# A change to a kernel

A Trainium2 kernel in raw Bass. Each change is traced through the code before it is run; then its result is given, and at the end why.

## The inputs

The reference program's inputs, by name, type and shape:

~~~text
x: float32 [3125, 256]
src: int32 [50000]
dst: int32 [50000]
edge_attr_64: float32 [50000, 64]
edge_weight: float32 [50000]
L0_gnn_W: float32 [256, 256]
L0_gnn_att_src: float32 [8, 32]
L0_gnn_att_dst: float32 [8, 32]
L0_gnn_bias: float32 [256]
L0_gnn_ln_w: float32 [256]
L0_gnn_ln_b: float32 [256]
L0_ffn_router_w: float32 [8, 256]
L0_ffn_w1: float32 [8, 256, 256]
L0_ffn_b1: float32 [8, 256]
L0_ffn_w2: float32 [8, 256, 256]
L0_ffn_b2: float32 [8, 256]
L1_gnn_W1: float32 [256, 576]
L1_gnn_b1: float32 [256]
L1_gnn_W2: float32 [256, 256]
L1_gnn_b2: float32 [256]
L1_gnn_W_ih: float32 [768, 256]
L1_gnn_b_ih: float32 [768]
L1_gnn_W_hh: float32 [768, 256]
L1_gnn_b_hh: float32 [768]
L1_ffn_router_w: float32 [32, 256]
L1_ffn_router_b: float32 [32]
L1_ffn_W1: float32 [32, 256, 64]
L1_ffn_b1: float32 [32, 64]
L1_ffn_W2: float32 [32, 64, 256]
L1_ffn_b2: float32 [32, 256]
L2_gnn_weight: float32 [256, 256]
L2_gnn_bias: float32 [256]
L2_ffn_Wr: float32 [256, 8]
L2_ffn_br: float32 [8]
L2_ffn_W1: float32 [8, 256, 256]
L2_ffn_b1: float32 [8, 256]
L2_ffn_g1: float32 [8, 256]
L2_ffn_be1: float32 [8, 256]
L2_ffn_m1: float32 [8, 256]
L2_ffn_v1: float32 [8, 256]
L2_ffn_W2: float32 [8, 256, 256]
L2_ffn_b2: float32 [8, 256]
L2_ffn_g2: float32 [8, 256]
L2_ffn_be2: float32 [8, 256]
L2_ffn_m2: float32 [8, 256]
L2_ffn_v2: float32 [8, 256]
L2_ffn_Wo: float32 [8, 256, 256]
L2_ffn_bo: float32 [8, 256]
L3_gnn_c1_w1: float32 [256, 256]
L3_gnn_c1_b1: float32 [256]
L3_gnn_c1_w2: float32 [256, 256]
L3_gnn_c1_b2: float32 [256]
L3_gnn_c1_g: float32 [256]
L3_gnn_c1_b: float32 [256]
L3_gnn_bn1_g: float32 [256]
L3_gnn_bn1_b: float32 [256]
L3_gnn_c2_w1: float32 [256, 256]
L3_gnn_c2_b1: float32 [256]
L3_gnn_c2_w2: float32 [256, 256]
L3_gnn_c2_b2: float32 [256]
L3_gnn_c2_g: float32 [256]
L3_gnn_c2_b: float32 [256]
L3_gnn_bn2_g: float32 [256]
L3_gnn_bn2_b: float32 [256]
L3_ffn_gate_w: float32 [256, 16]
L3_ffn_gate_b: float32 [16]
L3_ffn_w1: float32 [16, 256, 512]
L3_ffn_b1: float32 [16, 512]
L3_ffn_w2: float32 [16, 512, 256]
L3_ffn_b2: float32 [16, 256]
L3_ffn_gamma: float32 [256]
L3_ffn_beta: float32 [256]
~~~

## The kernel

This version passes the check below. Parts that the changes do not touch are left out, as marked.

~~~python
from contextlib import ExitStack, contextmanager
import concourse.bass as bass
from concourse import mybir
F32 = mybir.dt.float32
I32 = mybir.dt.int32
BF16 = mybir.dt.bfloat16
ALU = mybir.AluOpType
ACT = mybir.ActivationFunctionType
AX = mybir.AxisListType.X
N, D, E = 3125, 256, 50000
P = 125
NB = N // P
K = D // 128
EC = E // P
NT = (E + NB * 127) // 128 + 1
NT += -NT % 32
SLOTS = NT * 128
G = 8
GROUPS = NT // G
# ... lines 20 to 30 left out
class Chain:
    def __init__(self, eng, sem, base=0):
        self.eng, self.sem, self.base, self.n = eng, sem, base, 0
        self.meanwhile = None
    def step(self, ins):
        ins.then_inc(self.sem, 1)
        self.n += 1
    def sync(self):
        self.eng.wait_ge(self.sem, self.base + self.n)
    def link(self, ins):
        self.step(ins)
        if self.meanwhile:
            self.meanwhile()
        self.sync()
    def loop(self, i, per):
        body = Chain(self.eng, self.sem, self.base + self.n + i * per)
        body.per = per
# ... lines 48 to 59 left out
def phase(nc, name):
    with nc.cleanup_on_exit(), ExitStack() as ctx:
        def sb(what, shape, dt=F32):
            return ctx.enter_context(nc.sbuf_tensor(f"{name}_{what}", shape, dt))
# ... lines 64 to 74 left out
def move_rows(eng, to, from_, sem):
    eng.dma_start(to[SPLIT:P], from_[SPLIT:P]).then_inc(sem, 16)
    eng.dma_start(to[0:SPLIT], from_[0:SPLIT]).then_inc(sem, 16)
LEAD = 5
def move_rows_behind(eng, to, from_, sem, made):
    for t in range(0, NB, LEAD):
        eng.wait_ge(made, t + LEAD)
        move_rows(eng, to[:, t:t + LEAD], from_[:, t:t + LEAD], sem)
# ... lines 83 to 105 left out
EW = 2 + D
PADS = SLOTS - E
PADC = -(-PADS // P)
SC = EC + PADC
SG = 4
AHEAD = 3 * SG
# ... lines 112 to 133 left out
def pad_lanes(c):
    return min(P, PADS - c * P)
class Ranking:
    def __init__(self, S, sb, sem, name, bank, addr, blk):
        self.name, self.bank, self.addr, self.blk = name, bank, addr, blk
        self.key = sb(f"{name}_key", [P, EC])
        self.counted, self.based, self.step = sem(f"{name}_counted"), sem(f"{name}_based"), sem(f"{name}_step")
        self.ge = S.acc[:].rearrange("p t c -> p (t c)").bitcast(BF16)[:, 0:(NB + 1) * EC]\
            .rearrange("p (b e) -> p b e", e=EC)
        self.onehot = S.xn[:].rearrange("p t c -> p (t c)").bitcast(BF16)[:, 0:NB * EC]\
            .rearrange("p (b e) -> p b e", e=EC)
        h = (NB + 1) // 2
        first = S.xT[0:P].rearrange("p k n -> p (k n)")[:, 0:h * EC].rearrange("p (b e) -> p b e", e=EC)
        second = S.acc[:].rearrange("p t c -> p (t c)")[:, 0:(NB - h) * EC].rearrange("p (b e) -> p b e", e=EC)
# ... lines 148 to 153 left out
    def dve(self, dve, S, T, meanwhile=None):
        ch = Chain(dve, self.step)
# ... lines 156 to 158 left out
        for b in range(1, NB):
            ch.step(dve.tensor_scalar(ge[:, b, :], self.key[:], float(P * b), None, ALU.is_ge))
# ... lines 161 to 167 left out
        for b0, b1, cum in self.cum:
            ch.step(dve.tensor_copy(T.count[:, b0:b1], cum[:, :, EC - 1]))
# ... lines 170 to 181 left out
        ch.link(dve.tensor_scalar(T.base[:], T.start[0:P], 128.0, -1.0, ALU.mult, ALU.add))
        ch.step(dve.tensor_tensor_scan(T.pads_upto[:], T.one_t[:, 0:NB], T.free[:], 0.0, ALU.mult, ALU.add))
        ch.link(dve.tensor_tensor(T.base[:], T.base[:], S.ps[0:P, self.bank, 32:32 + NB], ALU.add))
        ch.link(dve.tensor_tensor(T.pads_upto[:], T.pads_upto[:], T.free[:], ALU.subtract))
        for b0, b1, cum in self.cum:
            for b in range(b0, b1):
                ch.step(dve.scalar_tensor_tensor(cum[:, b - b0, :], cum[:, b - b0, :], T.base[:, b:b + 1],
# ... lines 189 to 193 left out
        for n, (b0, b1, cum) in enumerate(self.cum):
            ch.step(dve.tensor_reduce(T.pos[:, n, 0:EC], cum.rearrange("p b e -> p e b"), AX, ALU.add))
        ch.step(dve.tensor_reduce(T.pos[:, 0, EC:SC], T.pad_terms[:].rearrange("p b e -> p e b"), AX, ALU.add))
        ch.sync()
        pos = T.pos[:, 0, :]
        ch.step(dve.tensor_tensor(pos[:, 0:EC], pos[:, 0:EC], T.pos[:, 1, 0:EC], ALU.add))
        ch.link(dve.tensor_tensor(pos[:, EC:SC], pos[:, EC:SC], T.pad_no[:], ALU.add))
        ch.link(dve.tensor_copy(T.hi_i[:], pos))
        ch.link(dve.tensor_scalar(T.hi_i[:], T.hi_i[:], 7, None, ALU.arith_shift_right))
# ... lines 203 to 209 stand in the diff
        ch.link(dve.tensor_scalar(self.blk[:], T.iota_t[:], T.start[:, 1:2], None, ALU.is_ge))
        for b in range(2, NB):
            ch.link(dve.scalar_tensor_tensor(self.blk[:], T.iota_t[:], T.start[:, b:b + 1], self.blk[:],
                                             ALU.is_ge, ALU.add))
        ch.link(dve.tensor_copy(S.blk[self.name][:], self.blk[0:1, :]))
class EdgeScatter:
# ... lines 216 to 223 stand in the diff
        self.groups, self.columns = 0, 0
    def load(self, sp, columns):
        view = self.S.edge_rows.rearrange("(p t) w -> p t w", p=P)
        for k in range(self.groups, self.groups + columns // SG):
# ... lines 228 to 234 stand in the diff
            k, m = c // SG, c % SG
            r = k % self.RING
            if m == 0:
                pool.wait_ge(self.loaded[r], ROWS_IN * (k // self.RING + 1))
                pool.sem_inc(self.go, 1)
            pool.indirect_dma_start(
                out=self.S.records["src"],
                out_offset=bass.IndirectOffsetOnAxis(ap=self.addr[:, c:c + 1], axis=0),
                in_=self.stage[:, r, m, :], in_offset=None).then_inc(self.scattered[r], 16)
        self.columns += columns
    def rest(self):
        return EC - self.columns
    def unloaded(self):
# ... lines 248 to 254 stand in the diff
                in_=self.pad[0:n, :], in_offset=None).then_inc(self.pads_out, 16)
        for r in range(self.RING):
            pool.wait_ge(self.scattered[r], 16 * SG * len(range(r, EC // SG, self.RING)))
        pool.wait_ge(self.pads_out, 16 * PADC)
class Tables:
    pass
def front(nc, S, A, scatter, gat):
    place, ntiles = place_vectors()
    S.column = {name: tile * 128 + at for name, (tile, at, _) in place.items()}
    AGROUPS = EC // AG
    node, most = gat.node, gat.most
    with phase(nc, "front") as (sb, sem):
        vec = sb("vec", [128, ntiles, 128])
        turned, loads, jobs, stores = turning(nc, S, A, sb, TURNED)
        vec_zero, consts, pads_set = sem("vec_zero"), sem("consts"), sem("pads_set")
        keys_in, loaded, blocks_turned, blocks_copied, stored = (
            sem(x) for x in ("keys_in", "loaded", "blocks_turned", "blocks_copied", "stored"))
# ... lines 272 to 277 left out
            loads.append((vec[at:at + rows, tile, :], src))
        T = Tables()
        T.one_t, T.ones_p, T.before = sb("one_t", [128, EC]), sb("ones_p", [P, 128]), sb("before", [P, P])
        T.iota_t, T.pad_no = sb("iota_t", [128, NT]), sb("pad_no", [P, PADC])
        T.count, T.total, T.free = sb("count", [P, NB]), sb("total", [128, NB]), sb("free", [128, NB])
        T.tiles_i, T.tiles = sb("tiles_i", [128, NB], I32), sb("tiles", [128, NB])
# ... lines 284 to 295 stand in the diff
            sem(x) for x in ("keys_ready", "staged", "scattered", "back_in", "taken"))
        attr, attr_t = sb("attr", [P, AR, AG, ED]), sb("attr_t", [ED, 2, AG, P])
        ring = sb("edge_ring", [P, ER, AG, EW])
        attr_in = [sem(f"attr_in{r}") for r in range(AR)]
        rows_stored = [sem(f"edge_rows_stored{r}") for r in range(ER)]
        attr_turned, attr_out, edge_product, edge_out = (
# ... lines 302 to 312 left out
        with nc.Block() as block:
            @block.sync
            def _(sp):
                sp.dma_start(key_i[:, 0], A["dst"].rearrange("(p t) -> p t", p=P)).then_inc(keys_in, 16)
                sp.dma_start(key_i[:, 1], A["src"].rearrange("(p t) -> p t", p=P)).then_inc(keys_in, 16)
                sp.dma_start(weight[:], A["edge_weight"].rearrange("(p t) -> p t", p=P)).then_inc(keys_in, 16)
# ... lines 319 to 321 left out
                for g in range(AR):
                    move_rows(sp, attr[:, g], attributes[:, g * AG:(g + 1) * AG, :], attr_in[g])
                move_rows(sp, S.x, A["x"].rearrange("(t p) d -> p t d", p=P), x_in)
# ... lines 325 to 333 left out
                for g in range(AGROUPS):
                    if g + AR < AGROUPS:
                        sp.wait_ge(attr_turned, g + 1)
                        move_rows(sp, attr[:, g % AR], attributes[:, (g + AR) * AG:(g + AR + 1) * AG, :],
                                  attr_in[g % AR])
                    sp.wait_ge(edge_out, 3 * (g + 1))
                    move_rows(sp, out[:, g * AG:(g + 1) * AG, :], ring[:, g % ER], rows_stored[g % ER])
                sp.wait_ge(blocks_copied, len(jobs))
                for to, from_ in stores:
                    sp.dma_start(to, from_).then_inc(stored, 16)
                sp.wait_ge(evacuated, NB)
# ... lines 345 to 351 stand in the diff
                for r in range(ER):
                    sp.wait_ge(rows_stored[r], ROWS_IN * len(range(r, AGROUPS, ER)))
            @block.gpsimd
            def _(pool):
                pool.memset(T.before[:], 1.0).then_inc(consts, 1)
                pool.memset(S.ident[:], 0.0).then_inc(consts, 1)
                pool.memset(S.ident_b[:], 0.0).then_inc(consts, 1)
                pool.iota(T.pad_no[:], pattern=[[P, PADC]], base=0, channel_multiplier=1,
                          allow_small_or_imprecise_dtypes=True).then_inc(consts, 1)
                pool.iota(T.iota_t[:], pattern=[[1, NT]], base=0, channel_multiplier=0,
# ... lines 362 to 368 stand in the diff
                                   base=0, pattern=[[-1, 128]], channel_multiplier=1).then_inc(consts, 1)
                pool.affine_select(out=S.ident_b[:], in_=S.ident_b[:], compare_op=ALU.not_equal, fill=1.0,
                                   base=0, pattern=[[-1, 128]], channel_multiplier=1).then_inc(consts, 1)
                pool.memset(vec[:], 0.0).then_inc(vec_zero, 1)
                pool.memset(pad[:], 0.0).then_inc(pads_set, 1)
                pool.memset(scatter.pad[:], 0.0).then_inc(pads_set, 1)
                pool.wait_ge(pads_set, 2)
                pool.memset(pad[:, 1:2], PAD_KEY).then_inc(pads_set, 1)
                pool.memset(scatter.pad[:, 0:1], PAD_KEY).then_inc(pads_set, 1)
                pool.wait_ge(pads_set, 4)
# ... lines 379 to 392 stand in the diff
                    if j >= 4:
                        pe.wait_ge(blocks_copied, j - 3)
                    pe.transpose(S.ps[0:cols, j % 4, 0:rows], from_, S.ident[0:rows, 0:rows])\
                        .then_inc(blocks_turned, 1)
                src.pe(pe, S, T)
# ... lines 398 to 437 left out
                        ins.then_inc(product, 1)
            @block.scalar
            def _(act):
                for j, (_, to, rows, cols) in enumerate(jobs):
                    act.wait_ge(blocks_turned, j + 1)
# ... lines 443 to 449 stand in the diff
                            act.wait_ge(edge_product, 2 * (g - 1))
                        act.wait_ge(attr_turned, g + 1)
                        act.copy(attr_t[:, g % 2], S.ps[0:ED, g % 2, 0:AG * P].rearrange("c (t e) -> c t e", e=P))\
                           .then_inc(attr_out, 1)
                    if g >= 1:
# ... lines 455 to 458 left out
                        act.copy(ring[:, h % ER, :, 0:2], stage[:, at, 0:2]).then_inc(edge_out, 1)
                        for t in range(0, AG, 2):
                            act.wait_ge(edge_product, 2 * h + t // 2 + 1)
                            act.copy(ring[:, h % ER, t:t + 2, 2:EW],
# ... lines 463 to 471 left out
                        act.wait_ge(product, t + 1)
                        act.copy(S.acc[:, t, 0:D].rearrange("p (c h) -> p h c", h=HEADS),
                                 S.ps[0:P, 3 + t % 3, 0:D].rearrange("p (h c) -> p h c", h=HEADS)).then_inc(evacuated, 1)
            @block.vector
            def _(dve):
# ... lines 477 to 486 stand in the diff
                    keys.link(dve.tensor_copy(stage[:, :, 2], weight[:]))
                dst.dve(dve, S, T, records)
                dve.sem_inc(staged, 1)
                dst.blocks(dve, S, T)
                ln = Chain(dve, ln_step)
# ... lines 492 to 522 left out
                dve.wait_ge(back_in, 16)
                dve.tensor_copy(S.end["dst"][:], back[:, :, 0]).then_inc(taken, 1)
                dve.tensor_copy(S.edge_w[:], back[:, :, 2]).then_inc(taken, 1)
                dve.scalar_tensor_tensor(S.local["dst"][:], dst.blk[:], -float(P), back[:, :, 1],
                                         ALU.mult, ALU.add).then_inc(taken, 1)
                dve.wait_ge(taken, 3)
def layer_norm(nc, S, name, turn=True, early_stats=None, on_sync=None, on_scalar=None):
# ... lines 530 to 575 left out
def inverse_root(ch, dve, S, src, eps, var, root, inv, var_ready, root_ready, n=1):
# ... lines 577 to 584 left out
class Group:
# ... lines 586 to 593 left out
    def since(self, back):
        assert isinstance(self.n, int) or self.least >= back
        return self.least >= back
    def tile_since(self, t, back):
        assert isinstance(self.n, int) or self.least * G + t >= back
        return self.least * G + t >= back
def pipeline(eng, *stages, groups=GROUPS, written_out=False):
    def step(i, g):
        for lag, stage in stages:
            n = U * i + (g - lag)
            if not isinstance(i, int):
                stage(Group(n, (g - lag) % U, i + (g - lag) // U, 2 * U + g - lag))
            elif 0 <= n < groups:
                stage(Group(n, n % U, n // U, n))
# ... lines 608 to 616 left out
def gather_groups(pool, ends, table, rows, free, gathered, go, after=None):
    for n in range(GROUPS):
# ... lines 619 to 621 left out
        for t in range(G):
            pool.indirect_dma_start(
                out=rows[:, n % U, t, :], out_offset=None, in_=table,
                in_offset=bass.IndirectOffsetOnAxis(ap=ends[:, n * G + t:n * G + t + 1], axis=0))\
# ... lines 626 to 630 left out
def one_hots(dve, S, q, onehot, local, selected):
    dve.tensor_tensor(onehot[:, q.slot % onehot.shape[1]], bc_mid(S.iota[:, 0:P], G), bc(local[:, q.tiles()], P),
# ... lines 633 to 635 left out
def accumulate(dve, S, q, ids, width, banks, summed, added, tiles=range(G)):
# ... lines 637 to 643 left out
def turn(pe, S, q, bank, onehot_b, selected, turned, turned_out, banks=2):
# ... lines 645 to 651 left out
def widen(act, S, q, bank, onehot_b, onehot, onehot_t, turned, turned_out, banks=2):
# ... lines 653 to 657 left out
class BlockIds:
    def __init__(self, nc, eng, blk, first=0, count=G):
        self.nc, self.engine, self.blk, self.first, self.count = nc, eng.engine, blk, first, count
    def of(self, q, t):
        if t == 0:
            _, self.values = self.nc.values_load_multi_w_load_instructions(
                self.blk[0:1, bass.ds(q.n * G + self.first, self.count)], engines=[self.engine], min_val=0, max_val=NB - 1,
# ... lines 665 to 677 left out
def gat(nc, S, A, tables, edges):
    ends, local, blk = S.end["dst"], S.local["dst"], S.blk["dst"]
    NEG = -float(2 ** 100)
# ... lines 681 to 683 left out
    with phase(nc, "gat") as (sb, sem):
# ... lines 685 to 687 left out
        ch = Chain(None, dve_step)
# ... lines 689 to 696 left out
        with nc.Block() as block, ExitStack() as ctx:
            def mb(what, shape, dt=F32):
                return ctx.enter_context(nc.sbuf_tensor(f"gat_{what}", shape, dt))
# ... lines 700 to 711 left out
            def _(sp):
# ... lines 713 to 715 left out
                move_rows(sp, own_rows, h_rows[:, 0:NB - 1], own_in)
                move_rows(sp, own_last, h_rows[:, NB - 1], own_in)
                sp.wait_ge(own_in, 2 * ROWS_IN)
            @block.gpsimd
            def _(pool):
                gather_groups(pool, ends, S.rows, rows, summed, gathered, go, lambda: edges.scatter(pool, 4))
            @block.vector
            def _(dve):
                early, late, sums = (BlockIds(nc, dve, blk, *x) for x in ((0, H), (H, H), (0, G)))
# ... lines 725 to 732 left out
                def select(q):
# ... lines 734 to 737 left out
                    one_hots(dve, S, q, onehot_b, local, selected)
                def greatest(half, ids):
                    def stage(q):
# ... lines 741 to 755 left out
                    return stage
# ... lines 757 to 783 left out
                def add_up(tiles):
                    def stage(q):
# ... lines 786 to 800 left out
                    return stage
# ... lines 802 to 805 left out
            def _(act):
                def evacuate(tiles):
                    def stage(q):
# ... lines 809 to 853 left out
            def _(pe):
                ids = BlockIds(nc, pe, blk)
                pe.wait_ge(tables_ready, 1)
                def spread_tile(t):
                    def stage(q):
# ... lines 859 to 873 left out
                def sum_of(t):
                    def stage(q):
# ... lines 876 to 968 left out
def expert_weights(nc, S, A, name, n, rule, weights, bias, comb, comb_t, b2=None, target=None, base=None,
                   picked=None, edges=None, early=None, onto=None, on_sync=None, on_scalar=None):
    with phase(nc, name) as (sb, sem):
# ... lines 972 to 977 left out
        ring = comb_t.shape[1] // P if comb_t is not None else 0
# ... lines 979 to 984 left out
        loaded, product, exp_ready, exp_done, combined, turned, emptied, biased, added = (
            sem(x) for x in ("loaded", "product", "exp_ready", "exp_done", "combined", "turned", "emptied",
                             "biased", "added"))
# ... lines 988 to 992 left out
        with nc.Block() as block:
# ... lines 994 to 1046 left out
            def _(dve):
# ... lines 1048 to 1069 left out
                if rule != "soft":
# ... lines 1071 to 1088 left out
                    ids = bc_mid(S.iota[0:P, 0:n], NB)
# ... lines 1090 to 1097 left out
                if base is not None and not isinstance(base, str):
                    ch.link(dve.tensor_tensor(target, target, base, ALU.add))
                if b2 is not None:
                    for t in range(NB):
# ... lines 1102 to 1105 left out
                        elif base is not None:
# ... lines 1107 to 1112 left out
def experts(nc, S, name, steps, w_first, w_second, w_last, F, act_first, act_second, comb, target,
            masked=None, edges=None, stats=None, b2=None):
    KF = F // 128
    deep = w_second is not None
    BANKS = 2 if (deep or masked is not None) else 4
    with phase(nc, name) as (sb, sem):
# ... lines 1119 to 1122 left out
        consts = sb("consts", [128, 2, len(act_first.tables) + len(act_second.tables if deep else ()), KF])
# ... lines 1124 to 1126 left out
        loaded = [sem(f"weights_loaded{h}") for h in range(2)]
# ... lines 1128 to 1141 left out
        with nc.Block() as block:
            if edges:
                @block.gpsimd
                def _(pool):
                    edges.scatter(pool, edges.rest())
                    edges.finish(pool)
            @block.sync
            def _(sp):
                def biases():
                    move_rows(sp, b2_s.rearrange("p e d -> p (e d)"), row(b2.rearrange("e d -> (e d)")), b2_in)
# ... lines 1152 to 1155 left out
                for e in range(steps if edges else 0):
# ... lines 1157 to 1163 left out
                    if e >= 1:
                        columns = edges.unloaded() // (steps - e)
                        edges.load(sp, columns - columns % SG if e + 1 < steps else edges.unloaded())
# ... lines 1167 to 1252 left out
            def _(act):
                def layer(i, j, src_sem, out_sem, out, bank0, fn, n0, free_after):
                    h, c = items[j]
                    at, width = cols(c)
                    for f in range(KF):
# ... lines 1258 to 1261 left out
                        mine = [consts[:, h, n0 + n, f:f + 1] for n in range(len(fn.tables))]
# ... lines 1263 to 1271 left out
                def fetch(i, h):
# ... lines 1273 to 1277 left out
                    for n, (table, at) in enumerate(tables):
                        src = table[:, bass.ds(e * KF + at, KF)] if later(i) else table[:, at + e * KF:at + (e + 1) * KF]
                        ins = act.copy(consts[:, h, n, :], src)
# ... lines 1281 to 1295 left out
            def _(dve):
# ... lines 1297 to 1303 left out
                for i in peeled(dve, PER):
                    for j in range(NI + (1 if masked is not None else 0)):
# ... lines 1306 to 1312 left out
                        for t in chunk_blocks(c):
                            m = h * NB + t
                            src, dst = S.ps[0:P, 4 + m % 4, 0:D], target[:, t, 0:D]
# ... lines 1316 to 1319 left out
                            dve.scalar_tensor_tensor(dst, bias, gate, dst, ALU.mult, ALU.add).then_inc(based, 1)
                            dve.wait_ge(last, i * 2 * NB + m + 1)
                            dve.wait_ge(based, i * 2 * NB + m + 1)
                            dve.scalar_tensor_tensor(dst, src, gate, dst, ALU.mult, ALU.add).then_inc(added, 1)
# ... lines 1324 to 1339 left out
def ffn0(nc, S, A, edges):
    with phase(nc, "ffn0") as (sb, sem):
        comb = sb("comb", [P, NB, 8])
        expert_weights(nc, S, A, "route0", 8, "top2", S.turned["L0_ffn_router_w"], None, comb, None,
                       target=S.x[:], base=S.xn[:], edges=edges)
# ... lines 1345 to 1356 left out
def mpnn(nc, S, A):
    ends, local, blk = S.end["src"], S.local["src"], S.blk["src"]
    w1t = S.turned["L1_gnn_W1"]
    with phase(nc, "mpnn") as (sb, sem):
        own = sb("own", [P, NB, 3, D], BF16)
        loaded, product, split, out_own, out_other, stored, back_in, taken = (
            sem(x) for x in ("loaded", "product", "split", "out_own", "out_other", "stored", "back_in", "taken"))
        with nc.Block() as block, ExitStack() as ctx:
            w1 = ctx.enter_context(nc.sbuf_tensor("mpnn_w1", [128, 2, K, D], F32))
            b1 = ctx.enter_context(nc.sbuf_tensor("mpnn_b1", [P, D], F32))
            whole = ctx.enter_context(nc.sbuf_tensor("mpnn_whole", [P, 3, D], F32))
            back = ctx.enter_context(nc.sbuf_tensor("mpnn_back", [128, NT, 2], F32))
            @block.sync
            def _(sp):
                for j in range(2):
# ... lines 1372 to 1378 stand in the diff
                sp.wait_ge(back_in, 16)
                sp.wait_ge(stored, NB // LEAD * ROWS_IN)
            @block.tensor
            def _(pe):
                pe.wait_ge(loaded, 48)
# ... lines 1384 to 1398 left out
            def _(dve):
# ... lines 1400 to 1411 left out
                dve.wait_ge(back_in, 16)
                dve.tensor_copy(ends[:], back[:, :, 1]).then_inc(taken, 1)
                dve.scalar_tensor_tensor(local[:], local[:], -float(P), back[:, :, 0],
# ... lines 1415 to 1420 left out
                             "rectified", "summed", "added", "ready"))
        with nc.Block() as block, ExitStack() as ctx:
            def mb(what, shape, dt=F32):
                return ctx.enter_context(nc.sbuf_tensor(f"mpnn_{what}", shape, dt))
            rows = mb("rows", [128, U, G, D + 1])
# ... lines 1426 to 1432 stand in the diff
                def load(q):
                    for half in range(2):
                        if q.since(1):
                            sp.wait_ge(joined, 2 * q.n - 1 + half)
                        tiles = bass.ds(q.n * G + half * (G // 2), G // 2)
                        sp.dma_start(edge[:, half], view[:, tiles, 2:EW]).then_inc(edges_in[half], 16)
# ... lines 1439 to 1443 left out
            def _(dve):
                ids = BlockIds(nc, dve, blk)
# ... lines 1446 to 1448 left out
                def select(q):
                    if q.since(2):
                        dve.wait_ge(widened, q.n - 1)
                    one_hots(dve, S, q, onehot_b, local, selected)
                def message(t):
                    def stage(q):
# ... lines 1455 to 1460 left out
                    return stage
                def join(half):
                    def stage(q):
# ... lines 1464 to 1469 left out
                    return stage
                pipeline(dve, (0, select), *(
                    stage for half in range(2) for stage in (
# ... lines 1473 to 1495 left out
            def _(pe):
                ids = BlockIds(nc, pe, blk)
# ... lines 1498 to 1505 left out
                def product_of(t):
                    def stage(q):
# ... lines 1508 to 1517 left out
                    return stage
                def sum_of(t):
                    def stage(q):
# ... lines 1521 to 1527 left out
                    return stage
                pe.wait_ge(ready, 2)
                pipeline(pe, (1, turn_one_hots), *(
                    stage for t in range(G) for stage in ((2, product_of(t)), (3, sum_of(t)))))
        gru(nc, S, A)
def gru(nc, S, A):
    with phase(nc, "gru") as (sb, sem):
# ... lines 1535 to 1540 left out
        (loaded, dve_step, turned, turned_out, aggregated, agg_out, gates, gates_out, sig, cand, tanh) = (
            sem(x) for x in ("loaded", "dve_step", "turned", "turned_out", "aggregated", "agg_out", "gates",
                             "gates_out", "sigmoids", "candidates", "tanhs"))
        with nc.Block() as block:
            @block.sync
            def _(sp):
                for dst, n in ((w2, "L1_gnn_W2"), (wi, "L1_gnn_W_ih"), (wh, "L1_gnn_W_hh")):
                    sp.dma_start(dst[:], S.turned[n].rearrange("(k p) f -> p k f", p=128)).then_inc(loaded, 16)
# ... lines 1549 to 1653 left out
def one_expert_each(nc, S, expert_of, node_of, slot_of, w1, b1, w2, weights_in, rows_out):
    T, RR = NODE_TILES, 6
    with phase(nc, "mlp1") as (sb, sem):
# ... lines 1657 to 1670 left out
        with nc.Block() as block:
# ... lines 1672 to 1677 left out
            def _(pool):
                pool.wait_ge(rows_out, ROWS_IN)
                for n in range(T):
                    if n >= RR:
                        pool.wait_ge(turned, n - RR + 1)
                    pool.indirect_dma_start(
                        out=rows[:, n % RR, :], out_offset=None, in_=S.rows_b,
                        in_offset=bass.IndirectOffsetOnAxis(ap=node_of[:, n:n + 1], axis=0))\
# ... lines 1686 to 1688 left out
                for t in range(NB):
                    pool.indirect_dma_start(
                        out=S.acc[:, t, 0:D], out_offset=None, in_=S.slots,
                        in_offset=bass.IndirectOffsetOnAxis(ap=slot_of[:, t:t + 1], axis=0))\
# ... lines 1693 to 1834 left out
def hyperbolic(nc, S, A):
    ends, local, blk = S.end["dst"], S.local["dst"], S.blk["dst"]
    FILL_EVERY = 2
    COEF = 32
    with phase(nc, "hyp") as (sb, sem):
        dve_step, act_ask, act_done = sem("dve_step"), sem("act_ask"), sem("act_done")
        ch = Chain(None, dve_step)
        with ExitStack() as ctx:
# ... lines 1843 to 1877 left out
            with nc.Block() as block, ExitStack() as ctx2:
                def mb(what, shape, dt=F32):
                    return ctx2.enter_context(nc.sbuf_tensor(f"hyp_{what}", shape, dt))
# ... lines 1881 to 1968 left out
                def _(pe):
                    ids = BlockIds(nc, pe, blk)
                    def look_up(tiles):
                        def stage(q):
# ... lines 1973 to 1985 left out
                    def total(tiles):
                        def stage(q):
# ... lines 1988 to 1997 left out
    with phase(nc, "hypn") as (sb, sem):
# ... lines 1999 to 2003 left out
        loaded, u_ready, turned, turned_out, product, emptied, factors, scaled, joined, rectified = (
            sem(x) for x in ("loaded", "u_ready", "turned", "turned_out", "product", "emptied", "factors", "scaled",
                             "joined", "rectified"))
# ... lines 2007 to 2014 left out
        with nc.Block() as block:
# ... lines 2016 to 2021 left out
            def _(dve):
# ... lines 2023 to 2031 left out
                def dot(out, a, b):
                    ch.step(dve.tensor_tensor_reduce(junk[:, made[0] % 4, :], a, b, 1.0, 0.0, ALU.mult, ALU.add, out))
                    made[0] += 1
                    if made[0] >= 4:
                        dve.wait_ge(dve_step, ch.base + ch.n - 3)
# ... lines 2037 to 2260 left out
def hyperconv(nc, S, A, n, hT, weights, loaded):
    ends, local, blk = S.end["dst"], S.local["dst"], S.blk["dst"]
    col = lambda v: S.pcol[:, S.column[f"L3_gnn_{v}"]:S.column[f"L3_gnn_{v}"] + K]
    source = S.xT if n == 1 else hT
    with phase(nc, f"conv{n}") as (sb, sem):
        w1, w2, b1 = weights[n - 1]
        dve_step, product, out, stored = (sem(x) for x in ("dve_step", "product", "out", "stored"))
        ch = Chain(None, dve_step)
# ... lines 2269 to 2294 left out
        with nc.Block() as block, ExitStack() as ctx:
            def mb(what, shape, dt=F32):
                return ctx.enter_context(nc.sbuf_tensor(f"conv{n}_{what}", shape, dt))
# ... lines 2298 to 2338 left out
        with nc.Block() as block, ExitStack() as ctx:
            def mb(what, shape, dt=F32):
                return ctx.enter_context(nc.sbuf_tensor(f"conv{n}_{what}", shape, dt))
# ... lines 2342 to 2423 left out
def hypergraph(nc, S, A, gate_weights):
    with phase(nc, "hgraph") as (sb, sem):
        hT = sb("hT", [128, K, N])
        loaded = sem("loaded")
        weights = [(sb(f"w1_{n}", [128, K, D]), sb(f"w2_{n}", [128, K, D]), sb(f"b1_{n}", [P, D])) for n in (1, 2)]
        def all_weights(sp):
            for n, (w1, w2, b1) in zip((1, 2), weights):
                for dst, v in ((w1, "w1"), (w2, "w2")):
                    sp.dma_start(dst[:], A[f"L3_gnn_c{n}_{v}"].rearrange("(k p) f -> p k f", p=128)).then_inc(loaded, 16)
# ... lines 2433 to 2441 left out
def sort_picks(nc, S, NE, PC, T, C, key, expert_of, node_of, begin, pick_of=None, slot_of=None, scratch=None):
    HALF = NE // 2
    with phase(nc, f"picks{NE}") as (sb, sem):
# ... lines 2445 to 2449 left out
        before, ones_b = sb("before", [P, P], BF16), sb("ones_b", [P, P], BF16)
# ... lines 2451 to 2453 left out
        iota_t, blk = sb("iota_t", [128, T]), sb("blk", [1, T])
        cum, pos = sb("cum", [P, NE, PC]), sb("pos", [P, PC])
        hi_i, hi = sb("hi_i", [P, PC], I32), sb("hi", [P, PC])
        part, col, pad = sb("part", [P, 1]), sb("col", [P, PC]), sb("pad", [128, T])
        number, none, half_i, half = sb("number", [128, T]), sb("none", [128, T]), sb("half_i", [128, T], I32), sb("half", [128, T])
        consts, dve_step, counted, ranks, placed, taken, numbered = (
            sem(x) for x in ("consts", "dve_step", "counted", "ranks", "placed", "taken", "numbered"))
        with nc.Block() as block:
# ... lines 2462 to 2465 left out
            def _(pool):
                pool.memset(before[:], 0.0).then_inc(consts, 1)
                pool.wait_ge(consts, 1)
                pool.affine_select(out=before[:], in_=before[:], compare_op=ALU.is_gt, fill=-1.0, base=0,
                                   pattern=[[1, P]], channel_multiplier=-1).then_inc(consts, 1)
                pool.memset(ones_b[:], 1.0).then_inc(consts, 1)
                pool.iota(iota_t[:], pattern=[[1, T]], base=0, channel_multiplier=0,
                          allow_small_or_imprecise_dtypes=True).then_inc(consts, 1)
                pool.iota(part[:], pattern=[[0, 1]], base=0, channel_multiplier=1,
                          allow_small_or_imprecise_dtypes=True).then_inc(consts, 1)
                pool.iota(col[:], pattern=[[1, PC]], base=1, channel_multiplier=0,
                          allow_small_or_imprecise_dtypes=True).then_inc(consts, 1)
                pool.iota(pad[:], pattern=[[1, T]], base=2 * N + 1, channel_multiplier=T,
                          allow_small_or_imprecise_dtypes=True).then_inc(consts, 1)
            @block.tensor
            def _(pe):
                pe.wait_ge(counted, 1)
                pe.wait_ge(consts, 7)
# ... lines 2484 to 2496 left out
            def _(dve):
# ... lines 2498 to 2529 left out
                dve.wait_ge(consts, 7)
                for g in range(PC // C):
# ... lines 2532 to 2534 left out
                    ch.step(dve.tensor_tensor(at_tile[:, g % 2, :, 0, :], bc_mid(iota_t[0:P], C), bc(hi[:, cols], T),
                                              ALU.is_equal))
                    ch.step(dve.tensor_tensor(at_row[:, g % 2], bc_mid(S.iota[0:P, :], C), bc(pos[:, cols], 128),
# ... lines 2538 to 2545 left out
                ch.link(dve.tensor_reduce(blk[:], begun[:], AX, ALU.add))
                ch.step(dve.tensor_copy(expert_of[:], blk[:]))
                dve.wait_ge(taken, PC // C)
                ch.link(dve.tensor_copy(number[:], S.ps[:, 5, 0:T]))
                ch.link(dve.scalar_tensor_tensor(number[:], number[:], float(PC), S.ps[:, 5, T:2 * T],
# ... lines 2551 to 2553 left out
                else:
                    ch.link(dve.scalar_tensor_tensor(none[:], number[:], 0.0, pad[:], ALU.is_equal, ALU.mult))
# ... lines 2556 to 2558 left out
                    ch.link(dve.tensor_scalar(node_of[:], half[:], float(N - 1), None, ALU.min))
def picked_experts(nc, S, expert_of, node_of, pick_of, w1, w1_in, w2, w2_in, rows_out, finale):
    KF, T, RR, LAG = F3 // 128, PICK_TILES, 6, 4
# ... lines 2562 to 2566 left out
    with phase(nc, "mlp") as (sb, sem):
# ... lines 2568 to 2579 left out
        with nc.Block() as block:
# ... lines 2581 to 2584 left out
            def _(pool):
                pool.wait_ge(rows_out, ROWS_IN)
                for n in range(T + LAG):
                    if n < T:
                        if n >= RR:
                            pool.wait_ge(turned, n - RR + 1)
                        pool.indirect_dma_start(
                            out=rows[:, n % RR, :], out_offset=None, in_=S.rows_b,
                            in_offset=bass.IndirectOffsetOnAxis(ap=node_of[:, n:n + 1], axis=0))\
                            .then_inc(gathered[n % RR], 16)
                    m = n - LAG
                    if m >= 0:
                        pool.wait_ge(evacuated, m + 1)
                        pool.indirect_dma_start(
                            out=S.choices, out_offset=bass.IndirectOffsetOnAxis(ap=pick_of[:, m:m + 1], axis=0),
                            in_=y[:, m % U, :], in_offset=None).then_inc(stored[m % U], 16)
# ... lines 2601 to 2678 left out
def weigh_and_norm(nc, S, pair, gamma, beta, affine, x_in, out):
    C = 5
    CHUNKS = NB // C
    with phase(nc, "final") as (sb, sem):
# ... lines 2683 to 2694 left out
        with nc.Block() as block:
            @block.sync
            def _(sp):
                for c in range(CHUNKS):
                    move_rows(sp, z[:, blocks(c)], choices[:, blocks(c)], z_in[c])
                for c in range(CHUNKS):
                    sp.wait_ge(ended, c + 1)
                    move_rows(sp, rows_out[:, blocks(c), :], S.x[:, blocks(c), :], stored)
# ... lines 2703 to 2772 left out
def ffn3(nc, S, A, out, gates):
    n = NE3
    with phase(nc, "ffn3") as (sb, sem):
# ... lines 2776 to 2778 left out
        expert_of = sb("expert_of", [1, PICK_TILES], I32)
        node_of, pick_of = sb("node_of", [128, PICK_TILES], I32), sb("pick_of", [128, PICK_TILES], I32)
# ... lines 2781 to 2784 left out
        with phase(nc, "second") as (sb2, _):
            w2 = sb2("w2", [128, n, 4, D])
            w1 = S.room[:, 0:n * K * F3].rearrange("p (e k f) -> p e k f", e=n, k=K)
            with phase(nc, "gates") as (sb3, _):
# ... lines 2789 to 2791 left out
                def x_to_memory(act):
                    move_rows(act, rows_x, S.x, x_out)
                def rows_to_memory(act):
                    move_rows(act, S.rows_b.rearrange("(p t) c -> p t c", t=NB), S.xn, rows_out)
# ... lines 2796 to 2805 left out
            def finale(sp, set_aside):
# ... lines 2807 to 2809 left out
                move_rows(sp, S.x, rows_x, x_in)
# ... lines 2811 to 2827 left out
def build(nc, A, out):
    S = Shared()
    with ExitStack() as ctx:
        def sb(name, shape, dt=F32):
            return ctx.enter_context(nc.sbuf_tensor(name, shape, dt))
        def dram(name, shape, dt=F32):
            return nc.dram_tensor(name, shape, dt, kind="Internal").ap()
        S.room = sb("room", [128, 2 * NB * D + K * N])
        S.x = S.room[0:P, 0:NB * D].rearrange("p (t d) -> p t d", d=D)
        S.xn = S.room[0:P, NB * D:2 * NB * D].rearrange("p (t d) -> p t d", d=D)
        S.xT = S.room[:, 2 * NB * D:].rearrange("p (k n) -> p k n", k=K)
        S.acc = sb("acc", [P, NB, XG])
        S.ident, S.iota, S.ident_b = sb("ident", [128, 128]), sb("iota", [128, 128]), sb("ident_b", [128, 128], BF16)
        S.pcol = sb("pcol", [128, place_vectors()[1] * 128])
        S.index = sb("index", [128, 7 * NT])
        index = [S.index[:, i * NT:(i + 1) * NT] for i in range(7)]
        S.end = {"dst": index[0].bitcast(I32), "src": index[1].bitcast(I32)}
        S.local = {"dst": index[2], "src": index[3]}
        S.blk = {"dst": index[4][0:1].bitcast(I32), "src": index[5][0:1].bitcast(I32)}
        S.edge_w = index[6]
# ... lines 2848 to 2854 stand in the diff
        S.choices = dram("choices", (2 * N + PICK_TILES * 128, D))
        S.rows_b = dram("rows_b", (N, D))
        S.slots = dram("slots", (NODE_TILES * 128, D))
        S.rows_c = dram("rows_c", (N, D + 1))
        for step in plan(nc, S, A, out):
            step()
# ... lines 2861 to 2873 left out
~~~

## The check

Each version is built for the chip and then run in the instruction-level simulator with its race detector on. The run must end, and the outputs must be finite and agree with the reference within bounds. A version can fail by a data race, a semaphore race, a deadlock, NaN or inf, wrong values, a read of memory that it has not written, or a refusal by the build. The simulator fills memory that was never written with NaN and refuses most reads of bytes that still belong to an earlier tile.

## Change 1, to the kernel above

~~~diff
--- before.py
+++ after.py
@@ -203,7 +203,7 @@
         hi = T.pos[:, 1, :]
         ch.link(dve.tensor_copy(hi, T.hi_i[:]))
         ch.link(dve.scalar_tensor_tensor(pos, hi, -128.0, pos, ALU.mult, ALU.add))
-        ch.link(dve.scalar_tensor_tensor(self.addr[:], pos, float(NT), hi, ALU.mult, ALU.add))
+        ch.link(dve.scalar_tensor_tensor(self.addr[0:P], pos, float(NT), hi, ALU.mult, ALU.add))
         self.ch = ch
     def blocks(self, dve, S, T):
         ch = self.ch
@@ -216,8 +216,8 @@
     RING = 3
     def __init__(self, S, A, sb, sem):
         self.S, self.A = S, A
-        self.addr, self.blk = sb("edge_slot", [P, SC], I32), S.local["src"]
-        self.stage, self.pad = sb("edge_stage", [P, self.RING, SG, EW]), sb("edge_pad", [P, EW])
+        self.addr, self.blk = sb("edge_slot", [128, SC], I32), S.local["src"]
+        self.stage, self.pad = sb("edge_stage", [128, self.RING, SG, EW]), sb("edge_pad", [128, EW])
         self.loaded = [sem(f"edge_rows_in{r}") for r in range(self.RING)]
         self.scattered = [sem(f"edge_rows_out{r}") for r in range(self.RING)]
         self.pads_out, self.go = sem("edge_pads_out"), sem("edge_go")
@@ -228,7 +228,7 @@
             r = k % self.RING
             if k >= self.RING:
                 sp.wait_ge(self.scattered[r], 16 * SG * (k // self.RING))
-            move_rows(sp, self.stage[:, r], view[:, k * SG:(k + 1) * SG, :], self.loaded[r])
+            move_rows(sp, self.stage[0:P, r], view[:, k * SG:(k + 1) * SG, :], self.loaded[r])
         self.groups += columns // SG
     def scatter(self, pool, columns):
         for c in range(self.columns, self.columns + columns):
@@ -248,7 +248,7 @@
         return EC - self.groups * SG
     def finish(self, pool):
         for c in range(PADC):
-            n = pad_lanes(c)
+            n = 128 if pad_lanes(c) == P else pad_lanes(c)
             pool.indirect_dma_start(
                 out=self.S.records["src"],
                 out_offset=bass.IndirectOffsetOnAxis(ap=self.addr[0:n, EC + c:EC + c + 1], axis=0),
@@ -284,12 +284,12 @@
         T.upto, T.start, T.base = sb("upto", [128, NB]), sb("start", [128, NB]), sb("base", [P, NB])
         T.pads_upto, T.pad_terms = sb("pads_upto", [128, NB]), sb("pad_terms", [P, NB, PADC])
         T.pos, T.hi_i = sb("pos", [P, 2, SC]), sb("hi_i", [P, SC], I32)
-        dst = Ranking(S, sb, sem, "dst", 7, sb("dst_addr", [P, SC], I32), sb("dst_blk", [128, NT]))
+        dst = Ranking(S, sb, sem, "dst", 7, sb("dst_addr", [128, SC], I32), sb("dst_blk", [128, NT]))
         src = Ranking(S, sb, sem, "src", 6, scatter.addr, scatter.blk)
         h = (NB + 1) // 2
         key_i = S.xT[0:P].rearrange("p k n -> p (k n)").bitcast(I32)[:, h * EC:(h + 2) * EC]\
             .rearrange("p (j e) -> p j e", j=2)
-        weight, pad = sb("weight", [P, EC]), sb("pad", [P, 3])
+        weight, pad = sb("weight", [P, EC]), sb("pad", [128, 3])
         back = sb("back", [128, NT, 3])
         stage = back[0:P, 0:EC, :]
         keys_ready, staged, scattered, back_in, taken = (
@@ -345,7 +345,7 @@
                 sp.wait_ge(scored, 1)
                 move_rows(sp, S.rows.rearrange("(t p) c -> p t c", p=P), S.acc, nodes_stored)
                 sp.wait_ge(scattered, 16 * SC)
-                sp.dma_start(back[:], S.records["dst"].rearrange("(p t) w -> p t w", p=128)).then_inc(back_in, 16)
+                sp.dma_start(back[:], S.records["dst"][0:SLOTS].rearrange("(p t) w -> p t w", p=128)).then_inc(back_in, 16)
                 sp.wait_ge(back_in, 16)
                 sp.wait_ge(nodes_stored, ROWS_IN)
                 sp.wait_ge(stored, 16 * len(stores))
@@ -362,7 +362,9 @@
                           allow_small_or_imprecise_dtypes=True).then_inc(consts, 1)
                 pool.iota(S.iota[:], pattern=[[1, 128]], base=0, channel_multiplier=0,
                           allow_small_or_imprecise_dtypes=True).then_inc(consts, 1)
-                pool.wait_ge(consts, 6)
+                for addr in (dst.addr, scatter.addr):
+                    pool.iota(addr[:], pattern=[[128 - P, SC]], base=SLOTS - P, channel_multiplier=1).then_inc(consts, 1)
+                pool.wait_ge(consts, 8)
                 pool.affine_select(out=T.before[:], in_=T.before[:], compare_op=ALU.is_gt, fill=0.0, base=0,
                                    pattern=[[1, P]], channel_multiplier=-1).then_inc(consts, 1)
                 pool.affine_select(out=S.ident[:], in_=S.ident[:], compare_op=ALU.not_equal, fill=1.0,
@@ -379,14 +381,14 @@
                 pool.wait_ge(staged, 1)
                 pool.sem_inc(scatter.go, 1)
                 for c in range(SC):
-                    n = P if c < EC else pad_lanes(c - EC)
+                    n = 128 if c < EC or pad_lanes(c - EC) == P else pad_lanes(c - EC)
                     pool.indirect_dma_start(
                         out=S.records["dst"],
                         out_offset=bass.IndirectOffsetOnAxis(ap=dst.addr[0:n, c:c + 1], axis=0),
-                        in_=stage[:, c, :] if c < EC else pad[0:n, :], in_offset=None).then_inc(scattered, 16)
+                        in_=back[:, c, :] if c < EC else pad[0:n, :], in_offset=None).then_inc(scattered, 16)
             @block.tensor
             def _(pe):
-                pe.wait_ge(consts, 9)
+                pe.wait_ge(consts, 11)
                 dst.pe(pe, S, T)
                 pe.wait_ge(loaded, 16 * len(loads))
                 for j, (from_, _, rows, cols) in enumerate(jobs):
@@ -443,7 +445,7 @@
                     act.copy(to, S.ps[0:cols, j % 4, 0:rows]).then_inc(blocks_copied, 1)
                 act.wait_ge(var_ready, 1)
                 act.activation(root[:], var[:], ACT.Sqrt).then_inc(root_ready, 1)
-                act.wait_ge(keys_ready, 7)
+                act.wait_ge(keys_ready, 9)
                 for g in range(AGROUPS + 1):
                     if g < AGROUPS:
                         if g >= 2:
@@ -477,10 +479,12 @@
                 keys = Chain(dve, keys_ready)
                 keys.step(dve.memset(T.one_t[:], 1.0))
                 keys.step(dve.memset(T.ones_p[:], 1.0))
+                keys.step(dve.memset(back[96:128, 0:EC, :], 0.0))
+                keys.step(dve.memset(scatter.stage[96:128], 0.0))
                 dve.wait_ge(keys_in, 48)
                 keys.step(dve.tensor_copy(dst.key[:], key_i[:, 0]))
                 keys.link(dve.tensor_copy(src.key[:], key_i[:, 1]))
-                dve.wait_ge(consts, 9)
+                dve.wait_ge(consts, 11)
                 def records():
                     keys.step(dve.tensor_copy(stage[:, :, 0], src.key[:]))
                     keys.step(dve.tensor_copy(stage[:, :, 1], dst.key[:]))
@@ -1372,7 +1376,7 @@
                     sp.dma_start(w1[:, j], w1t[j * D:(j + 1) * D, :].rearrange("(k p) f -> p k f", p=128))\
                       .then_inc(loaded, 16)
                 sp.dma_start(b1[:], row(A["L1_gnn_b1"])).then_inc(loaded, 16)
-                sp.dma_start(back[:], S.records["src"].rearrange("(p t) w -> p t w", p=128)[:, :, 0:2],
+                sp.dma_start(back[:], S.records["src"][0:SLOTS].rearrange("(p t) w -> p t w", p=128)[:, :, 0:2],
                              allow_slow_non_contiguous=True).then_inc(back_in, 16)
                 sp.wait_ge(loaded, 48)
                 move_rows_behind(sp, S.rows_b.rearrange("(t p) c -> p t c", p=P), S.acc[:, :, 0:D], stored, out_other)
@@ -1426,7 +1430,7 @@
             onehot_b, onehot = mb("onehot_b", [128, 2, G, P], BF16), mb("onehot", [128, 2, G, P])
             onehot_t = mb("onehot_t", [P, 2, G, 128], BF16)
             edge = mb("edge", [128, 2, G // 2, D])
-            view = S.records["src"].rearrange("(p t) w -> p t w", p=128)
+            view = S.records["src"][0:SLOTS].rearrange("(p t) w -> p t w", p=128)
             PB = 4
             @block.sync
             def _(sp):
@@ -2848,7 +2852,7 @@
         S.x2 = sb("x2", [P, NB])
         S.ps = ctx.enter_context(nc.psum_tensor("ps", [128, 8, 512], F32))
         S.turned = {n: dram(f"turned_{n}", (c, r)) for n, r, c in TURNED + TURNED_LATER}
-        S.records = {"dst": dram("records_dst", (SLOTS, 3)), "src": dram("records_src", (SLOTS, EW))}
+        S.records = {"dst": dram("records_dst", (SLOTS + (128 - P) * SC, 3)), "src": dram("records_src", (SLOTS + (128 - P) * SC, EW))}
         S.edge_rows = dram("edge_rows", (E, EW))
         S.rows = dram("rows", (N, XG))
         S.rows_x = dram("rows_x", (N, D))
~~~

### Trace

**Step 1. The hunks.**
- `self.addr[:]` becomes `self.addr[0:P]` in the ranking's last DVE write.
- `edge_slot`, `edge_stage` and `edge_pad` grow from 125 to 128 partitions.
- `load` moves rows into `self.stage[0:P, r]`.
- `finish` uses n = 128 where `pad_lanes(c) == P`.
- `dst_addr` and `pad` grow to 128 partitions.
- The `back` load in front reads `S.records["dst"][0:SLOTS]`.
- Pool adds two iotas, into `dst.addr` and `scatter.addr`; its `consts` wait goes from 6 to 8.
- The front scatter uses 128 lanes and reads `back[:, c, :]`; PE waits `consts` 11.
- ACT waits `keys_ready` 9.
- DVE adds memsets of `back[96:128, 0:EC, :]` and `scatter.stage[96:128]`; it waits `consts` 11.
- Two mpnn views of `records["src"]` are cut to `[0:SLOTS]`.
- Both `records` tensors gain `(128 - P) * SC` rows.

**Step 2. Constants.** NB = 25 and EC = 400. NT = (50000 + 3175) // 128 + 1 = 415 + 1 = 416, already a multiple of 32. SLOTS = 53248, PADS = 3248, PADC = 26, SC = 426. `pad_lanes` gives 125 for c = 0..24 and 3248 − 3125 = 123 for c = 25.

**Step 3. Do the spare lanes get valid, distinct rows?** The iota gives addr[p, c] = 53123 + 3c + p.
- c = 0: lanes 125..127 give 53248, 53249, 53250.
- c = 1: 53251..53253.
- c = 200: 53848..53850.
- c = 424, the last column with 128 lanes: 54520..54522.
- c = 425 would reach 54525, but only 123 lanes are issued there.

The tensor has 53248 + 3·426 = 54526 rows, so every address is in range. No spare row repeats, and none falls below SLOTS. The Trainium skill's page on DMA warns that a repeated destination index within one scatter keeps one writer's data; no index repeats here. The dtype is int32, so 54525 is held exactly.

**Step 4. Can the iota overwrite ranked addresses?** It also fills lanes 0..124, which DVE must overwrite later. `consts` increments run: three memsets and three iotas make 6, the two new iotas 8, the three `affine_select` calls 11. DVE runs `dve.wait_ge(consts, 11)` before `dst.dve(...)`, and 11 is the total, so both iotas have landed before any ranked write. The order is iota, then `self.addr[0:P]`. PE's wait of 11 is the same total, so `T.before` and `S.ident` are ready. Pool's wait of 8 holds the selects behind every earlier write, the memsets they read included.

**Step 5. Shapes of the ranked write.** `pos` and `hi` are `[P, SC]` slices of `T.pos`, 125 by 426; `self.addr[0:P]` is 125 by 426. They match, for both rankings. All start in quadrant 0.

**Step 6. Do the new memsets race with the record columns?** `back[96:128, 0:EC, :]` overlaps `stage`, which is `back[0:P, 0:EC, :]`, on partitions 96..124. Same-engine program order is not enough on DVE. The `keys` steps count `one_t` 1, `ones_p` 2, back memset 3, stage memset 4, `dst.key` 5, and `src.key` as a link at 6. That link waits `keys_ready >= 6`, so both memsets are complete before `records()` can run. Then columns 0 and 1 make 7 and 8, and the `weight` link makes 9 and waits. ACT's `wait_ge(keys_ready, 9)` therefore covers all three record columns before `stage[:, at, 0:2]` is read; the old 7 moved by exactly the two new steps. Whether a left-out line waits on `keys_ready` cannot be seen.

**Step 7. Are all 128 source lanes written for the front scatter?** For c < 400 lanes 0..124 come from `records()` and lanes 125..127 hold the memset zeros, including c = 399, since the memset covers 0:EC. For c from 400 to 424 `pad[0:128]` is used; `pool.memset(pad[:], 0.0)` covers the larger tile, and its column 1 is set after `wait_ge(pads_set, 2)`. Pool waits `pads_set` 4, then `staged` 1. DVE issues `staged` after `dst.dve`; its `keys` chain was drained by its own link. The final writer of `dst.addr` is a `ch.link`, also waited. Source `[128, 3]` and offsets `[128, 1]` agree for c < 425; at c = 425 both have 123 lanes.

**Step 8. Completion of the front scatter.** There are still 426 DMAs adding 16 each, and SP waits `16 * SC` = 6816. Only then does the load overwrite `back`, so no scatter is still reading the wider source. The zeroed lanes are overwritten too. `[0:SLOTS]` is 53248 = 128·416 rows, which fits `back` `[128, 416, 3]`. Real records and pads total 50000 + 3248, so each row read was written.

**Step 9. Could the stage memset hit loaded edge rows?** `move_rows` writes lanes up to 124, overlapping the memset on 96..124. The `load` calls in front or gat are left out. What is loaded is `edge_rows`, stored from `ring` only after `edge_out`, which ACT raises after `keys_ready` 9. A load that waits for its source is thus behind the memset. Lanes 125..127 are never targeted by `load`, so their zeros last over all ring trips: k = 0, k = 3 reusing r = 0, and k = 99 on r = 0. Destination `stage[0:P, r]` is `[125, 4, 258]`, equal to the view slice.

**Step 10. Pads of the edge scatter.** `finish` sends c = 0..24 with 128 lanes and c = 25 with 123. `edge_pad` is zeroed on all 128 partitions, then column 0 is set. Column EC + c uses spare rows from 53248 + 1200 upward, distinct from edge columns. The final waits count DMAs, not lanes: `16 * PADC` and 16·4 per group are unchanged.

**Step 11. mpnn views.** `back` there is `[128, 416, 2]`, and `[0:SLOTS]` gives exactly that after the column slice. Without the slice 54526 would not divide by 128; both printed views are sliced. `edge` reads use n·8 + 4·half tiles, last start 412 with 4 tiles, ending at 416. Any use of `S.records` in left-out lines cannot be judged.

**Step 12. Legality and space.** The memsets start at partition 96 with 32 lanes, a quadrant start. The iotas write SBUF on Pool, with no PSUM involved. The wider tiles have the same bytes per partition, and allocation reserves them on all partitions, so SBUF use does not grow. For an iota base of 53123 the Trainium skill states no limit.

**Step 13. Forecast.** No printed line leads to a fault. The riskiest new access is the 128-lane read of `back[:, c, :]` with `dst.addr[0:n]`; it is closed by the `keys` link at 6, by `dve.wait_ge(consts, 11)`, and by `pool.wait_ge(staged, 1)`. What remains is the unseen users of `keys_ready` and `records`. The version should pass.

Verdict before the run: it passes the check (chance of passing: 87 in 100).

### Result

The version passed the check. It also gave the right result on a Trainium2 chip.

## Why change 1 passed

A near version failed with a data race:

~~~text
RaceCondition: Single-core race (core 0)
WRITE(records_dst) without proper synchronization with prior op WRITE(records_dst) that updates front_scattered to 16, but this WRITE only waited on front_scattered >= 0. Both are SDMA packets (numbered per (queue, engine) ring, over the whole run, in the order their producers registered them): prior is packet #0 on SWDGE queue 0 (qPoolDynamic) engine 15; current is packet #1 on SWDGE queue 0 (qPoolDynamic) engine 15: same ring (engine 15), but no packet from #0 up to (not including) #1 carries DMB or WB, and a bit on the later packet itself orders nothing before it. Remedy: DMB or WB on the e [cut]
[cut]
~~~

From that version to this one:

~~~diff
--- before.py
+++ after.py
@@ -364,5 +364,5 @@
                           allow_small_or_imprecise_dtypes=True).then_inc(consts, 1)
                 for addr in (dst.addr, scatter.addr):
-                    pool.iota(addr[:], pattern=[[0, SC]], base=SLOTS - P, channel_multiplier=1).then_inc(consts, 1)
+                    pool.iota(addr[:], pattern=[[128 - P, SC]], base=SLOTS - P, channel_multiplier=1).then_inc(consts, 1)
                 pool.wait_ge(consts, 8)
                 pool.affine_select(out=T.before[:], in_=T.before[:], compare_op=ALU.is_gt, fill=0.0, base=0,
@@ -2853,5 +2853,5 @@
         S.ps = ctx.enter_context(nc.psum_tensor("ps", [128, 8, 512], F32))
         S.turned = {n: dram(f"turned_{n}", (c, r)) for n, r, c in TURNED + TURNED_LATER}
-        S.records = {"dst": dram("records_dst", (SLOTS + 128 - P, 3)), "src": dram("records_src", (SLOTS + 128 - P, EW))}
+        S.records = {"dst": dram("records_dst", (SLOTS + (128 - P) * SC, 3)), "src": dram("records_src", (SLOTS + (128 - P) * SC, EW))}
         S.edge_rows = dram("edge_rows", (E, EW))
         S.rows = dram("rows", (N, XG))
~~~

The delicate place is the destination of the three spare lanes. Every scatter column in front with 128 lanes also writes lanes 125..127, and the columns are issued without a wait between them. `pattern=[[128 - P, SC]], base=SLOTS - P` gives lane p of column c the row 53123 + 3c + p: 53248..53250 for column 0, 53251..53253 for column 1, and 54520..54522 for column 424. No row is named twice, and `SLOTS + (128 - P) * SC` = 54526 rows hold them all. The loads take only `[0:SLOTS]`.

In the near version the step is 0, so all columns send those lanes to rows 53248..53250, in a tensor of 53251 rows. The message reports a write of `records_dst` against a prior write that raises `front_scattered` to 16, while the later one waited only for >= 0. That is likely column 1 against column 0. Both packets are on one SWDGE ring with no barrier between them. The deciding rule is in the message; the Trainium skill's page on DMA agrees: two DMAs are unordered, even on the same engine, without a completion wait. Distinct rows remove the need for order.

The other inputs hold too: the memsets fill the spare source lanes, and `dve.wait_ge(consts, 11)` puts the ranked addresses after the iota.

The trace in hindsight. The forecast was right. Step 3 decided it: it computed the rows for columns 0, 1, 200 and 424 and found none repeated and none past 54525. Its warning from the skill covers repeats within one scatter, while the near run shows repeats across scatters; the distinct rows it counted close both. The final step named the source read and the waits as the riskiest access, rather than the spare destination rows. Step 9 rested partly on left-out `load` calls, and steps 6 and 11 left unseen users of `keys_ready` and `S.records` open. The pass settles these for the simulator, and the iota base 53123 was accepted by the build. The chip run gave the right result.

To carry over. When a scatter is widened with dummy lanes, compute their destination rows across all scatters in flight, not only within one, and check that the rows are distinct, inside the tensor and outside what is read back.
